# A change to a kernel

A Trainium2 kernel in raw Bass. Each change is traced through the code before it is run; then its result is given, and at the end why.

## The inputs

The reference program's inputs, by name, type and shape:

~~~text
L0_attn_x: float32 [4, 2048, 256]
L0_attn_W_in: float32 [256, 264]
L0_attn_b_in: float32 [264]
L0_attn_W_g: float32 [264, 8]
L0_attn_b_g: float32 [8]
L0_attn_W_out: float32 [264, 256]
L0_attn_b_out: float32 [256]
L0_ffn_wg: float32 [32, 256]
L0_ffn_w1: float32 [32, 256, 256]
L0_ffn_w2: float32 [32, 256, 256]
L0_ffn_w3: float32 [32, 256, 256]
L0_ffn_sw1: float32 [256, 256]
L0_ffn_sw2: float32 [256, 256]
L0_ffn_sw3: float32 [256, 256]
~~~

## The kernel

This version passes the check below. Parts that the changes do not touch are left out, as marked.

~~~python
import concourse.bass as bass
from concourse import mybir
from contextlib import ExitStack
F32 = mybir.dt.float32
F32R = mybir.dt.float32r
BF16 = mybir.dt.bfloat16
I32 = mybir.dt.int32
U32 = mybir.dt.uint32
ALU = mybir.AluOpType
ACT = mybir.ActivationFunctionType
X = mybir.AxisListType.X
P = 128
D = 256
KD = D // P
B, S = 4, 2048
N = B * S
TILES = N // P
GT = 4
GN = GT * P
GROUPS = N // GN
SD = 8
E = 32
EG = 8
KEEP_GROUPS = 4
K = 4
CAP = int(1.25 * N * K / E)
PAIR = 2 * P
PAIRS = CAP // PAIR - 1
STRIDE = CAP + PAIR
LOGIT_ROW = 64
GATE_COLS = LOGIT_ROW + E
NORM_CHUNKS = ((0,), (1,), (2, 3), (4, 5, 6, 7), (8, 9, 10, 11), (12, 13, 14, 15))
ROW = D + 1 + E
TOK = D
WCOL = D + 1
FAR = 65536.0
CHUNK = 2
CHUNKS = TILES // CHUNK
SLOTS = 4
POOL_ADDS = range(13, CHUNKS - 1, 2)
A_PAIRS = N // PAIR
EPS_LN = 1e-5
EPS_W = 1e-9
MARKER = -8.0
MARK = 8.0
SCATTERS = 16 * GT * K
NORM_STEPS = 4
ROUTE_STEPS = 32
def build(nc, x, w_in, b_in, w_g, b_g, w_out, b_out, wg, w1, w2, w3, sw1, sw2, sw3, out):
    ctx = ExitStack()
    with ctx:
        def sb(name, shape, dt=F32):
            return ctx.enter_context(nc.sbuf_tensor(name, shape, dt))
        def bank(name):
            return ctx.enter_context(nc.psum_tensor(name, [P, 512], F32))
        def sem(name):
            return ctx.enter_context(nc.semaphore(name))
        slot_rows = nc.dram_tensor("slot_rows", (E * STRIDE, ROW), F32).ap()
        y_dram = nc.dram_tensor("y_sum", (N, D), F32).ap()
# ... lines 60 to 73 left out
        before = sb("before", [P, P], BF16)
        ones = sb("ones", [P, P], BF16)
        first_row = sb("first_row", [1, E], BF16)
        first_row_f = sb("first_row_f", [P, E])
        row_limit = sb("row_limit", [P, E])
        iota_f = sb("iota_f", [P, E])
# ... lines 80 to 107 left out
        with ExitStack() as first_phase:
            def sb_first(name, shape, dt=F32R):
                return first_phase.enter_context(nc.sbuf_tensor(name, shape, dt))
# ... lines 111 to 138 left out
        def carve(parts, n):
            at[0] += n
            return scratch[0:parts, at[0] - n:at[0]]
# ... lines 142 to 159 left out
        def bank_tiles(c):
            return banks[c % len(banks)][:, :].rearrange("p (t c) -> p t c", t=CHUNK)
# ... lines 162 to 191 left out
        state_high2 = sem("state_high2")
        state_low = sem("state_low")
        h1_ready = sem("h1_ready")
        h3_ready = sem("h3_ready")
        silu_ready = sem("silu_ready")
        act_ready = sem("act_ready")
        acth_ready = sem("acth_ready")
        actl_ready = sem("actl_ready")
        down_ready = sem("down_ready")
        z_ready = sem("z_ready")
        z_stored = sem("z_stored")
# ... lines 203 to 217 left out
        count_step = sem("count_step")
        counts_ready = sem("counts_ready")
        zero_ready = sem("zero_ready")
        raw_loaded = [sem(f"raw_loaded{n}") for n in range(3)]
# ... lines 222 to 224 left out
        row_loaded = [sem(f"row_loaded{n}") for n in range(len(row_in))]
        meta_taken = sem("meta_taken")
        y_ready = sem("y_ready")
        added = [sem(f"added{n}") for n in range(PAIRS + 1)]
# ... lines 229 to 236 left out
        LOADS = 12
        def weight_view(w):
            return w.rearrange("(k p) n -> p k n", p=P)
        def raw_view(n):
            return raw[:, n, :].rearrange("p (k n) -> p k n", k=KD)
# ... lines 242 to 249 left out
        def tail_tokens(c):
            return slice(CHUNK * P * c, CHUNK * P * (c + 1))
        def tail_tiles(c):
            return slice(CHUNK * c, CHUNK * (c + 1))
        def y_buf(c):
            flat, part = y_homes[c]
            return flat[:, part * CHUNK * D:(part + 1) * CHUNK * D].rearrange("p (t c) -> p t c", t=CHUNK)
        def is_zero(v):
            return isinstance(v, int) and v <= 0
        def norm_chunk(g):
            return next(n for n, groups in enumerate(NORM_CHUNKS) if g in groups)
        def norm_cols(chunk):
            groups = NORM_CHUNKS[chunk]
            return slice(groups[0] % SLOTS * GT, (groups[-1] % SLOTS + 1) * GT)
        def norm_column(g):
            return g % SLOTS * GT
        def tile_cols(a, t):
            return a[:, :].rearrange("p (k t c) -> p k t c", k=KD, t=2)[:, :, t, :]
        def region(i):
            return slice(i * PAIR, i * PAIR + PAIR)
        def expert_loop(eng, section):
            section(0, 0, True)
            with eng.Fori(0, E // 2 - 1) as i:
                section(i * 2 + 1, 1, False)
                section(i * 2 + 2, 0, False)
            section(E - 1, 1, False)
        def next_fills(e, slot):
            return e + 1 + (slot == PAIRS - 1)
        def adds_done(e, slot):
            return 32 * e + 16 * (slot == 0)
        def adds_before(e, slot):
            return adds_done(e - (slot == 0), slot)
        class PairCounter:
            def __init__(self, eng, name):
                self.eng, self.pairs, self.fifths = eng, eng.alloc_register(name + "_pair"), \
                    eng.alloc_register(name + "_fifth")
                eng.reg_mov(self.pairs, 0)
                eng.reg_mov(self.fifths, 0)
                self.flags, self.flag = eng.alloc_register(name + "_flags"), eng.alloc_register(name + "_flag")
            def load_flags(self):
                low = self.eng.value_load(flags[0:1, 0:1], min_val=0, max_val=2 ** (E // 2) - 1)
                high = self.eng.value_load(flags[0:1, E // 2:E // 2 + 1], min_val=0, max_val=2 ** (E // 2) - 1)
                self.eng.reg_mov(self.flags, high)
                self.eng.reg_mul(self.flags, self.flags, 2 ** (E // 2))
                self.eng.reg_add(self.flags, self.flags, low)
            def next_flag(self):
                self.eng.reg_alu(self.flag, self.flags, 1, ALU.bitwise_and)
                self.eng.reg_alu(self.flags, self.flags, 1, ALU.logical_shift_right)
                return self.eng.snap(self.flag)
            def now(self):
                return self.eng.snap(self.pairs)
            def fifths_now(self):
                return self.eng.snap(self.fifths)
            def next(self, slot):
                self.eng.reg_add(self.pairs, self.pairs, 1)
                if slot == PAIRS:
                    self.eng.reg_add(self.fifths, self.fifths, 1)
        def slots(eng, count, body):
            for slot in range(PAIRS):
                body(slot)
            with eng.If(count.next_flag() > 0):
                body(PAIRS)
        @block.sync
        def _(sp):
            def load_x(g):
                if g >= SLOTS:
                    sp.wait_ge(x_loaded[g % SLOTS], 16 * (g // SLOTS))
                sp.dma_start(x_all[:, GT * g:GT * g + GT, :],
                             x_flat[GN * g:GN * g + GN, :].rearrange("(t p) c -> p t c", p=P)
                             ).then_inc(x_loaded[g % SLOTS], 16)
# ... lines 320 to 325 left out
            for n, w in enumerate((sw1, sw3, sw2)):
                sp.dma_start(raw_view(n), weight_view(w)).then_inc(raw_loaded[n], 16)
            for g in range(2, GROUPS):
                load_x(g)
            with sp.Fori(0, A_PAIRS) as q:
                sp.wait_ge(z_ready, 2 * q + 2)
                sp.dma_start(y_dram[bass.ds(q * PAIR, PAIR), :].rearrange("(t p) c -> p t c", p=P),
                             yw[:, :, :]).then_inc(z_stored, 16)
            def load_raw(e, n):
                sp.wait_ge(wh_ready, 3 * e + 1 + n)
                sp.wait_ge(wl_ready, 3 * e + 1 + n)
                sp.dma_start(raw_view(n), (w1, w3, w2)[n][bass.ds(e, 1), :, :].rearrange("a (k p) n -> p (a k) n", p=P)
                             ).then_inc(raw_loaded[n], 16)
            zeros = sp.alloc_register("sp_zeros")
            sp.reg_mov(zeros, 0)
            def store_zeros(e):
                n = sp.value_load(n_rows[0:1, bass.ds(e, 1)], min_val=0, max_val=CAP)
                stores = sp.value_load(n_zeros[0:1, bass.ds(e, 1)], min_val=1, max_val=PAIRS)
                with sp.Fori(0, stores) as j:
                    row = nc.s_assert_within(e * STRIDE + n + j * PAIR, 0, E * STRIDE - PAIR,
                                             skip_runtime_bounds_check_because="the last store starts before the "
                                             "fifth pair, or there is one store, behind at most CAP rows")
                    sp.dma_start(slot_rows[bass.ds(row, PAIR), :].rearrange("(t p) c -> p t c", p=P),
                                 zero_rows).then_inc(zeros_stored, 16)
                    sp.reg_add(zeros, zeros, 16)
            sp.wait_ge(state_low, A_PAIRS)
            sp.wait_ge(state_high2, A_PAIRS)
            sp.wait_ge(dispatch_ready, GROUPS)
            for n in range(3):
                load_raw(0, n)
            sp.wait_ge(counts_ready, 1)
            sp.wait_ge(zero_ready, 1)
            store_zeros(0)
            for n in range(SLOTS):
                sp.wait_ge(scattered[n], 16 + SCATTERS * (GROUPS // SLOTS))
            taken, transposed = sp.alloc_register("sp_taken"), sp.alloc_register("sp_transposed")
            sp.reg_mov(taken, 0)
            sp.reg_mov(transposed, A_PAIRS)
            def load_rows(e, j, buf, free=True, zeros_too=False):
                if free:
                    sp.reg_add(taken, taken, 1)
                    sp.reg_add(transposed, transposed, 1)
                this_taken, this_transposed, stored = sp.snap(taken), sp.snap(transposed), sp.snap(zeros)
                if zeros_too:
                    sp.wait_ge(zeros_stored, stored)
                if free:
                    sp.wait_ge(xt_ready, this_transposed)
                    sp.wait_ge(meta_taken, this_taken)
                sp.dma_start(row_in[buf], slot_rows[bass.ds(e * STRIDE + j * PAIR, PAIR), :]
                             .rearrange("(t p) c -> p t c", p=P)).then_inc(row_loaded[buf], 16)
            def section(e, ahead):
                fifth = sp.value_load(has_fifth[0:1, bass.ds(e, 1)], min_val=0, max_val=1)
                def next_first(buf):
                    if ahead:
                        load_rows(e + 1, 0, buf, zeros_too=True)
                    else:
                        load_rows(0, 0, buf)
                with sp.If(fifth > 0):
                    load_rows(e, PAIRS, PAIRS - 1)
                    next_first(PAIRS)
                with sp.If(fifth < 1):
                    next_first(PAIRS - 1)
                if ahead:
                    for n in range(3):
                        if ahead > 1:
                            load_raw(e + 2, n)
                            if n == 0:
                                store_zeros(e + 2)
                        load_rows(e + 1, n + 1, n)
            load_rows(0, 0, PAIRS - 1, False, zeros_too=True)
            for n in range(3):
                load_rows(0, n + 1, n, False)
# ... lines 398 to 404 left out
            for _ in range(PAIRS):
                sp.reg_add(taken, taken, 1)
                sp.reg_add(transposed, transposed, 1)
            taken_all, transposed_all = sp.snap(taken), sp.snap(transposed)
            sp.wait_ge(xt_ready, transposed_all)
            sp.wait_ge(meta_taken, taken_all)
            for c in range(CHUNKS):
                if c in POOL_ADDS:
                    sp.wait_ge(out_ready_pool, POOL_ADDS.index(c) + 1)
                else:
                    sp.wait_ge(out_ready, sum(n not in POOL_ADDS for n in range(c + 1)))
                sp.dma_start(out_flat[tail_tokens(c), :].rearrange("(t p) c -> p t c", p=P),
                             s_all[:, tail_tiles(c), :]).then_inc(out_stored, 16)
            sp.wait_ge(out_stored, 16 * CHUNKS)
        @block.gpsimd
        def _(pool):
            pool.memset(ident[:, :], 0.0).then_inc(consts_ready, 1)
            pool.memset(before[:, :], 0.0).then_inc(consts_ready, 1)
            pool.memset(ones[:, :], 1.0).then_inc(consts_ready, 1)
            pool.iota(first_row_f[:, :], [[STRIDE, E]], 0, 0, allow_small_or_imprecise_dtypes=True).then_inc(consts_ready, 1)
            pool.iota(row_limit[:, :], [[STRIDE, E]], CAP, 0, allow_small_or_imprecise_dtypes=True).then_inc(consts_ready, 1)
            pool.iota(iota_f[:, :], [[1, E]], 0, 0, allow_small_or_imprecise_dtypes=True).then_inc(consts_ready, 1)
            pool.iota(token[:, :], [[P, TILES]], 0, 1, allow_small_or_imprecise_dtypes=True).then_inc(consts_ready, 1)
            pool.wait_ge(consts_ready, 7)
            pool.affine_select(out=ident[:, :], in_=ident[:, :], compare_op=ALU.not_equal, fill=1.0, base=0,
                               pattern=[[-1, P]], channel_multiplier=1).then_inc(consts_ready, 1)
            pool.affine_select(out=before[:, :], in_=before[:, :], compare_op=ALU.is_ge, fill=1.0, base=0,
                               pattern=[[-1, P]], channel_multiplier=1).then_inc(consts_ready, 1)
            slot_bound = pool.to_reg(E * STRIDE - 1)
            token_bound = pool.to_reg(N - 1)
            def hold(sm, value):
                pool.wait_ge(sm, value)
                pool.sem_inc(held, 1)
            for n in range(SLOTS):
                pool.dma_start(primer[0:1, :], wg[n:n + 1, 0:1]).then_inc(scattered[n], 16)
                pool.wait_ge(scattered[n], 16)
            for g in range(GROUPS):
                slot = g % SLOTS
                hold(dispatch_ready, g + 1)
                for t in range(GT):
                    for k in range(K):
                        pool.indirect_dma_start(
                            slot_rows, bass.IndirectOffsetOnAxis(dest_idx[slot][:, t, k:k + 1], 0),
                            rows[slot][:, t, :], None, bounds_check=slot_bound, oob_is_err=False
                        ).then_inc(scattered[slot], 16)
            pool.wait_ge(z_stored, 16 * A_PAIRS)
            pool.dma_start(primer[0:1, :], wg[0:1, 0:1]).then_inc(added[PAIRS], 16)
            pool.dma_start(primer[1:2, :], wg[0:1, 0:1]).then_inc(added[0], 16)
            count = PairCounter(pool, "pool")
            def add_pair(slot):
                p = count.now()
                buf = slot
                for t in range(2):
                    hold(y_ready, 2 * p + t + 3)
                    pool.indirect_dma_start(
                        y_dram, bass.IndirectOffsetOnAxis(y_idx[:, buf, t:t + 1], 0), y_out[buf][:, t, :], None,
                        bounds_check=token_bound, oob_is_err=False, compute_op=ALU.add).then_inc(added[buf], 16)
                count.next(slot)
            def all_added(e):
                for slot in range(PAIRS):
                    pool.wait_ge(added[slot], adds_done(e, slot))
                pool.wait_ge(added[PAIRS], 32 * count.fifths_now() + 16)
            def section(e, w_slot, is_first):
                def body(slot):
                    if not (is_first and slot == 0):
                        add_pair(slot)
                    if slot == 0 and not is_first:
                        all_added(e)
                slots(pool, count, body)
            pool.wait_ge(counts_ready, 1)
            count.load_flags()
            expert_loop(pool, section)
            add_pair(0)
            all_added(E)
            pool.sem_inc(held, 1)
            hold(xh_ready, count.now() + (A_PAIRS + 1))
            hold(xl_ready, count.now() + (A_PAIRS + 1))
            for c in range(CHUNKS):
                pool.dma_start(y_buf(c), y_dram[tail_tokens(c), :].rearrange("(t p) c -> p t c", p=P)
                               ).then_inc(y_loaded[c], 16)
            for c in POOL_ADDS:
                pool.wait_ge(gated, c + 1)
# ... lines 487 to 489 left out
        def _(pe):
# ... lines 491 to 512 left out
            for m in range(KD):
                for j in range(KD):
                    mm(yb[:, m * SD:m * SD + SD], s_wint[:, j, m * P:m * P + P], s_wg[:, j, :], start=(j == 0), stop=False)
                mm(yb[:, m * SD:m * SD + SD], s_wint8[:, m * P:m * P + P], s_wg8, start=False, stop=True)
            for j in range(KD):
                mm(gb[0:SD, 0:1], s_wg[:, j, :], s_bin[:, j:j + 1], start=(j == 0), stop=False)
            mm(gb[0:SD, 0:1], s_wg8, b_in_state[:, :], start=False, stop=True)
            for j in range(KD):
                mm(ls[0][0:1, 0:D], s_bin[:, j:j + 1], s_wout[:, j, :], start=(j == 0), stop=False)
            mm(ls[0][0:1, 0:D], s_one, s_bout, start=False, stop=True).then_inc(setup_pe, 1)
            def transposes(rows_t):
                for k in range(KD):
                    for t in range(2):
                        last = nc.tensor.transpose(xt[:, k * PAIR + t * P:k * PAIR + t * P + P],
                                                   rows_t[:, t, k * P:k * P + P], ident[:, :])
                last.then_inc(xt_ready, 1)
            def up(p, wts, cols, between=None):
                pe.wait_ge(xh_ready, p + 1)
                pe.wait_ge(xl_ready, p + 1)
                for n, (dst, taken, made) in enumerate(((h1, silu_ready, h1_ready), (h3, act_ready, h3_ready))):
                    if not is_zero(p):
                        pe.wait_ge(taken, p)
                    for m in range(KD):
# ... lines 536 to 542 left out
                    ins.then_inc(made, 1)
                    if n == 0 and between is not None:
                        between()
            def down(p, wts, taken):
                for sm, v in taken:
                    if not is_zero(v):
                        pe.wait_ge(sm, v)
                for t in range(2):
                    pe.wait_ge(acth_ready, 2 * p + t + 1)
                    pe.wait_ge(actl_ready, 2 * p + t + 1)
                    for k in range(KD):
                        c = k * PAIR + t * P
                        dst = yb[:, t * D:t * D + D]
                        mm(dst, acth[:, c:c + P], wts[:, 4, k, :], start=(k == 0), stop=False)
                        mm(dst, acth[:, c:c + P], wts[:, 5, k, :], start=False, stop=False)
                        ins = mm(dst, actl[:, c:c + P], wts[:, 4, k, :], start=False, stop=(k == KD - 1))
                ins.then_inc(down_ready, 1)
            def positions(g):
                pe.wait_ge(chosen_ready, g + 1)
                pe.wait_ge(seen_ready, g + 1)
                if not is_zero(g):
                    pe.wait_ge(pos_taken, g)
                for t in range(GT):
                    mm(pos[:, t, :], before[:, :], chosen[:, t, :], start=True, stop=False)
                    for u in range(t):
                        mm(pos[:, t, :], ones[:, :], chosen[:, u, :], start=False, stop=False)
                    mm(pos[:, t, :], ones[:, :], seen[:, :], start=False, stop=False)
                    ins = mm(pos[:, t, :], ones[0:1, :], first_row[:, :], start=False, stop=True)
                ins.then_inc(pos_ready, 1)
            def s_inputs(p):
# ... lines 573 to 582 left out
            def add_states(p, i):
                pe.wait_ge(state_high2, p + 1)
                pe.wait_ge(state_low, p + 1)
                for t in range(2):
                    cols = slice(i * PAIR + t * P, i * PAIR + t * P + P)
                    mm(ls[t][:, 0:D], state_hl[:, cols], wo[:, :], start=False, stop=True).then_inc(ls_ready, 1)
            def transpose_tokens(p):
                pe.wait_ge(xn_ready, 2 * p + 2)
                if p > 0:
                    pe.wait_ge(xh_ready, p)
                    pe.wait_ge(xl_ready, p)
                    pe.wait_ge(lg_taken, p)
                transposes(rows[p // 2 % SLOTS][:, p % 2 * 2:p % 2 * 2 + 2, :])
            def gate_inputs(p):
                pe.wait_ge(xh_ready, p + 1)
                pe.wait_ge(xl_ready, p + 1)
                if p > 0:
                    pe.wait_ge(tanh_ready, p)
                    pe.wait_ge(gated_in, p)
                    pe.wait_ge(lt_ready, p)
                cols = region(p % 2)
                dst = gb[0:GATE_COLS, 0:PAIR]
                for k in range(KD):
# ... lines 606 to 609 left out
            def logit_transposes(p):
                pe.wait_ge(lt_ready, p + 1)
                for t in range(2):
                    last = nc.tensor.transpose(xt[:, t * E:t * E + E], logits_t[:, t * P:t * P + P], ident[0:E, 0:E])
                last.then_inc(lg_ready, 1)
            transpose_tokens(0)
            pe.wait_ge(setup_act, SETUP_ACT)
            pe.wait_ge(setup_dve, SETUP_DVE)
            gate_inputs(0)
            s_inputs(0)
            logit_transposes(0)
            pe.wait_ge(wh_ready, 3)
            pe.wait_ge(wl_ready, 3)
            for p in range(A_PAIRS):
                g, i = divmod(p, 2)
                has_next = p < A_PAIRS - 1
                if has_next:
                    transpose_tokens(p + 1)
                if p == 0:
                    pe.wait_ge(bias_moved, 16)
                add_states(p, i)
                def meanwhile():
                    if has_next:
                        gate_inputs(p + 1)
                    if p > 0:
                        down(p - 1, w_hl[1], [(z_ready, 2 * p - 2)])
                    if has_next:
                        logit_transposes(p + 1)
                    if i == 1:
                        positions(g)
                up(p, w_hl[1], region(i), meanwhile)
                if has_next:
                    s_inputs(p + 1)
            down(A_PAIRS - 1, w_hl[1], [(z_ready, 2 * A_PAIRS - 2)])
            pe.wait_ge(seen_ready, GROUPS + 1)
            mm(cnt, ones[:, :], seen[:, :], start=True, stop=True).then_inc(cnt_ready, 1)
            count = PairCounter(pe, "pe")
            def look_ahead(q, buf, fills):
                pe.wait_ge(row_loaded[buf], fills * 16)
                pe.wait_ge(xh_ready, q + A_PAIRS)
                pe.wait_ge(xl_ready, q + A_PAIRS)
                transposes(row_in[buf])
            def down_before(q, wts):
                down(q + (A_PAIRS - 1), wts, [(y_ready, q * 2)])
            look_ahead(0, PAIRS - 1, 1)
            pe.wait_ge(z_ready, 2 * A_PAIRS)
            pe.wait_ge(counts_ready, 1)
            count.load_flags()
            def section(e, w_slot, is_first):
                def body(slot):
                    q = count.now()
                    fills = count.fifths_now() + 1 if slot == PAIRS else next_fills(e, slot)
                    up(q + A_PAIRS, w_hl[w_slot], bass.ds((q % 2) * PAIR, PAIR),
                       lambda: look_ahead(q + 1, slot, fills))
                    if slot > 0:
                        down_before(q, w_hl[w_slot])
                    elif not is_first:
                        down_before(q, w_hl[1 - w_slot])
                    count.next(slot)
                pe.wait_ge(wh_ready, e * 3 + 6)
                pe.wait_ge(wl_ready, e * 3 + 6)
                slots(pe, count, body)
            expert_loop(pe, section)
            down_before(count.now(), w_hl[1])
        @block.scalar
        def _(sc):
            av = nc.scalar.activation
            n_setup = [0]
            def done(ins):
                n_setup[0] += 1
                ins.then_inc(setup_act, 1)
            sc.dma_start(s_wg, w_g[0:D, :].rearrange("(k p) c -> p k c", p=P)).then_inc(small_loaded, 16)
            sc.dma_start(s_wg8, w_g[D:D + SD, :]).then_inc(small_loaded, 16)
            sc.dma_start(s_bin, b_in[0:D].rearrange("(k p) -> p k", p=P),
                           allow_slow_non_contiguous=True).then_inc(small_loaded, 16)
            sc.dma_start(b_in_state[:, :], b_in[D:D + SD].rearrange("(p a) -> p a", a=1)).then_inc(small_loaded, 16)
            sc.dma_start(s_bg, b_g.rearrange("(p a) -> p a", a=1)).then_inc(small_loaded, 16)
            sc.dma_start(s_bout, b_out.rearrange("(a p) -> a p", a=1)).then_inc(small_loaded, 16)
            def norm_sd(chunk):
                sc.wait_ge(var_ready, chunk + 1)
                cols = norm_cols(chunk)
                av(sd[:, cols], sd[:, cols], ACT.Sqrt).then_inc(sd_ready, 1)
            def normalise(g, tiles):
                slot = g % SLOTS
                sc.wait_ge(norm_ready, norm_chunk(g) + 1)
                if g >= SLOTS:
                    sc.wait_ge(scattered[slot], g // SLOTS * SCATTERS + 16)
                for t in tiles:
                    c = norm_column(g) + t
                    av(rows[slot][:, t, 0:D], x_all[:, g * GT + t, :], ACT.Identity, bias=shift[:, c:c + 1],
                       scale=rstd[:, c:c + 1]).then_inc(xn_ready, 1)
# ... lines 701 to 718 left out
            def split_high(wts, loads, matrices=range(3)):
                for n in matrices:
                    sc.wait_ge(raw_loaded[n], loads)
                    av(wts[:, 2 * n, :, :], raw_view(n), ACT.Copy).then_inc(wh_ready, 1)
            assert n_setup[0] == SETUP_ACT
            def exps(g):
                sc.wait_ge(centred, g + 1)
                av(ex[:, :, :], ex[:, :, :], ACT.Exp).then_inc(exp_ready, 1)
            def take_s(p):
                for t in range(2):
                    sc.wait_ge(ls_ready, 2 * p + t + 1)
                    av(s_all[:, 2 * p + t, :], ls[t][:, 0:D], ACT.Copy).then_inc(ls_taken, 1)
            def take_logits_t(p):
                sc.wait_ge(gb_ready, p + 1)
                if p > 0:
                    sc.wait_ge(lg_ready, p)
                av(logits_t[:, :], gb[LOGIT_ROW:GATE_COLS, 0:PAIR], ACT.Copy).then_inc(lt_ready, 1)
            def take_logits(p):
                g, i = divmod(p, 2)
                sc.wait_ge(lg_ready, p + 1)
                if g > 0:
                    sc.wait_ge(centred, g)
                av(logits[:, 2 * i:2 * i + 2, :], xt[:, 0:2 * E].rearrange("p (t e) -> p t e", t=2), ACT.Copy
                   ).then_inc(lg_taken, 1)
            def xhigh(p, cols, wait=None):
                sc.wait_ge(xt_ready, p + 1)
                if wait is not None:
                    sc.wait_ge(*wait)
                av(xh[:, :, cols], xt[:, :].rearrange("p (k t) -> p k t", k=KD), ACT.Copy).then_inc(xh_ready, 1)
            def silu(p):
                sc.wait_ge(h1_ready, p + 1)
                if not is_zero(p):
                    sc.wait_ge(actl_ready, 2 * p)
                av(act[:, :], h1[:, :], ACT.Silu).then_inc(silu_ready, 1)
            def act_high(p):
                sc.wait_ge(act_ready, p + 1)
                if not is_zero(p):
                    sc.wait_ge(down_ready, p)
                for t in range(2):
                    av(tile_cols(acth, t), tile_cols(act, t), ACT.Copy).then_inc(acth_ready, 1)
            def take_z(p):
                sc.wait_ge(down_ready, p + 1)
                if not is_zero(p):
                    sc.wait_ge(z_stored, 16 * p)
                for t in range(2):
                    av(yw[:, t, :], yb[:, t * D:t * D + D], ACT.Copy).then_inc(z_ready, 1)
            def gates(p):
                sc.wait_ge(gb_ready, p + 1)
                if is_zero(p):
                    sc.wait_ge(wl_ready, 3)
                else:
# ... lines 770 to 775 left out
            def states_high(p, i):
                sc.wait_ge(states_ready, p + 1)
                if not is_zero(p - 1):
                    sc.wait_ge(ls_ready, 2 * p - 2)
                av(state_hl[0:SD, region(i)], states[:, region(i)], ACT.Copy).then_inc(state_high, 1)
                av(state_hl[64:64 + SD, region(i)], states[:, region(i)], ACT.Copy).then_inc(state_high2, 1)
            xhigh(0, region(0))
            split_high(w_hl[1], 16)
            sc.wait_ge(setup_dve, SETUP_DVE)
            sc.dma_start(wo[97:98, :].bitcast(F32), bias_low).then_inc(bias_moved, 16)
            take_logits_t(0)
            gates(0)
            take_logits(0)
            normalise(0, range(2, 4))
            states_high(0, 0)
            for p in range(A_PAIRS):
                g, i = divmod(p, 2)
                has_next = p < A_PAIRS - 1
                if has_next:
                    xhigh(p + 1, region(1 - i), (h3_ready, p) if p > 0 else None)
                take_s(p)
                silu(p)
                if has_next:
                    take_logits_t(p + 1)
                    gates(p + 1)
                    take_logits(p + 1)
                if i == 0:
                    exps(g)
                    if g in (0, 2, 6, 10):
                        norm_sd(norm_chunk(g + 2))
                if has_next:
                    states_high(p + 1, 1 - i)
                if g < GROUPS - 1:
                    normalise(g + 1, range(2 * i, 2 * i + 2))
                if p > 0:
                    take_z(p - 1)
                act_high(p)
            take_z(A_PAIRS - 1)
            split_high(w_hl[0], 32)
            av(warm[:, :], iota_f[0:1, 0:1], ACT.Silu)
            count = PairCounter(sc, "act")
            xhigh(A_PAIRS, region(0), (h3_ready, A_PAIRS - 1))
            sc.wait_ge(counts_ready, 1)
            count.load_flags()
            def section(e, w_slot, is_first):
                def body(slot):
                    q = count.now()
                    p = q + A_PAIRS
                    silu(p)
                    xhigh(p + 1, bass.ds(((q + 1) % 2) * PAIR, PAIR), (h3_ready, p))
                    act_high(p)
                    if slot < 3 and not (isinstance(e, int) and e == E - 1):
                        if slot == 0:
                            sc.wait_ge(down_ready, p)
                        split_high(w_hl[1 - w_slot], e * 16 + 48, (slot,))
                    count.next(slot)
                slots(sc, count, body)
            expert_loop(sc, section)
            for c in range(CHUNKS):
                sc.wait_ge(y_loaded[c], 16)
                if c >= len(banks):
                    sc.wait_ge(gated, c + 1 - len(banks))
                av(bank_tiles(c), y_buf(c), ACT.Silu).then_inc(silu_y, 1)
        @block.vector
        def _(ve):
            v = nc.vector
            n_const = [0]
            def const(ins):
                n_const[0] += 1
                ins.then_inc(dve_consts, 1)
            const(v.memset(s_one, 1.0))
            const(v.memset(wo[:, :].bitcast(F32), 0.0))
            for values, n in ((g_max, EG), (g_top, 8), (masked, E), (e_top, 8)):
                const(v.memset(values[:, :, n:n + 4], MARKER))
            const(v.memset(wgh[:, :, :].bitcast(F32), 0.0))
            const(v.memset(wgl[:, :, :].bitcast(F32), 0.0))
            const(v.memset(state_hl[0:96, :].bitcast(F32), 0.0))
            const(v.memset(state_hl[96:P, :].bitcast(F32), 1.0))
            ve.wait_ge(consts_ready, 9)
            const(v.tensor_copy(first_row[:, :], first_row_f[0:1, :]))
            assert n_const[0] == DVE_CONSTS
            v.memset(seen[:, :], 0.0).then_inc(seen_ready, 1)
            def settled(sm, value, n=0):
                ve.wait_ge(sm, value)
                v.memset(pad[:, n:n + 1], 0.0)
            def statistics(g):
                ve.wait_ge(x_loaded[g % SLOTS], g // SLOTS * 16 + 16)
                if g > 0:
                    ve.wait_ge(mean_ready, g * GT)
                for t in range(GT):
                    v.bn_stats(stats[:, t, :], x_all[:, g * GT + t, :]).then_inc(stats_ready, 1)
                settled(stats_ready, g * GT + GT, 1)
                for t in range(GT):
                    v.bn_aggr(mean_var[:, norm_column(g) + t, :], stats[:, t, :]).then_inc(mean_ready, 1)
            def variances(chunk):
                cols = norm_cols(chunk)
                ve.wait_ge(mean_ready, (NORM_CHUNKS[chunk][-1] + 1) * GT)
                v.tensor_scalar(sd[:, cols], mean_var[:, cols, 1], EPS_LN, None, ALU.add).then_inc(var_ready, 1)
            def norm_link(ins, value):
                ins.then_inc(norm_step, 1)
                ve.wait_ge(norm_step, value)
            def norm_prepare(chunk):
                half_var, rstd0, newton = s_norm if chunk < 3 else norm_scratch
                cols, done = norm_cols(chunk), chunk * NORM_STEPS
                ve.wait_ge(sd_ready, chunk + 1)
                v.tensor_scalar(half_var[:, cols], mean_var[:, cols, 1], -0.5, -0.5 * EPS_LN, ALU.mult, ALU.add)
                norm_link(v.reciprocal(rstd0[:, cols], sd[:, cols]), done + 1)
                norm_link(v.tensor_tensor(newton[:, cols], rstd0[:, cols], rstd0[:, cols], ALU.mult), done + 2)
                v.tensor_tensor(newton[:, cols], newton[:, cols], half_var[:, cols], ALU.mult).then_inc(norm_step, 1)
            def norm_finish(chunk):
                half_var, rstd0, newton = s_norm if chunk < 3 else norm_scratch
                cols, done = norm_cols(chunk), chunk * NORM_STEPS
                ve.wait_ge(norm_step, done + 3)
                if chunk > 2:
                    ve.wait_ge(xn_ready, NORM_CHUNKS[chunk][0] * GT)
                norm_link(v.scalar_tensor_tensor(rstd[:, cols], newton[:, cols], 1.5, rstd0[:, cols], ALU.add, ALU.mult),
                          done + 4)
                v.scalar_tensor_tensor(shift[:, cols], mean_var[:, cols, 0], -1.0, rstd[:, cols], ALU.mult, ALU.mult
                                       ).then_inc(norm_ready, 1)
# ... lines 895 to 897 left out
            def done(ins):
                n_setup[0] += 1
                ins.then_inc(setup_dve, 1)
            norm_prepare(0)
            norm_finish(0)
            ve.wait_ge(setup_pe, 1)
            done(v.tensor_copy(s_wint8, pb[0:SD, 0:D]))
            statistics(1)
            variances(1)
            ve.wait_ge(setup_act, 5)
            done(v.tensor_tensor(wgl[:, :, LOGIT_ROW:GATE_COLS], h1[:, 0:KD * E].rearrange("p (k e) -> p k e", k=KD),
                                 wgh[:, :, LOGIT_ROW:GATE_COLS].bitcast(F32), ALU.subtract))
            done(v.tensor_tensor(wgl[:, :, 32:40], s_win[:, :, D:D + SD], wgh[:, :, 32:40].bitcast(F32), ALU.subtract))
            done(v.tensor_tensor(wo[64:64 + SD, :], s_wout8, wo[0:SD, :].bitcast(F32), ALU.subtract))
            ve.wait_ge(setup_pe, 3)
            done(v.tensor_scalar(gate_bias[:, :], gb[0:SD, 0:1], s_bg, 0.5, ALU.add, ALU.mult))
            ve.wait_ge(setup_act, 6)
            done(v.tensor_tensor(wgl[:, :, 0:SD], yb[:, 0:KD * SD].rearrange("p (k c) -> p k c", k=KD),
                                 wgh[:, :, 0:SD].bitcast(F32), ALU.subtract))
            ve.wait_ge(setup_act, 8)
            done(v.tensor_tensor(wcl[:, :, :], h3[:, :].rearrange("p (k c) -> p k c", k=KD),
                                 wch[:, :, :].bitcast(F32), ALU.subtract))
            done(v.tensor_tensor(bias_low.bitcast(F32R), ls[0][0:1, 0:D], wo[96:97, :].bitcast(F32), ALU.subtract))
            assert n_setup[0] == SETUP_DVE
            def split_low(wts, splits, matrices=range(3)):
                for n in matrices:
                    ve.wait_ge(wh_ready, splits + n)
                    v.tensor_tensor(wts[:, 2 * n + 1, :, :], raw_view(n), wts[:, 2 * n, :, :].bitcast(F32),
                                    ALU.subtract).then_inc(wl_ready, 1)
            def xlow(p, cols, wait=None):
                ve.wait_ge(xh_ready, p + 1)
                if wait is not None:
                    ve.wait_ge(*wait)
                v.tensor_tensor(xl[:, :, cols], xt[:, :].rearrange("p (k t) -> p k t", k=KD),
                                xh[:, :, cols].bitcast(F32), ALU.subtract).then_inc(xl_ready, 1)
            def gate_act(p):
                ve.wait_ge(h3_ready, p + 1)
                ve.wait_ge(silu_ready, p + 1)
                v.tensor_tensor(act[:, :], act[:, :], h3[:, :], ALU.mult).then_inc(act_ready, 1)
            def act_low(p):
                if not is_zero(p):
                    ve.wait_ge(down_ready, p)
                for t in range(2):
                    ve.wait_ge(acth_ready, 2 * p + t + 1)
                    v.tensor_tensor(tile_cols(actl, t), tile_cols(act, t), tile_cols(acth, t).bitcast(F32),
                                    ALU.subtract).then_inc(actl_ready, 1)
            def recurrence(p, i, starts):
                ve.wait_ge(gate_ready, p + 1)
                v.scalar_tensor_tensor(omg, gb[32:32 + SD, 0:PAIR], b_in_state[:, :], omg, ALU.add, ALU.mult
                                       ).then_inc(gated_in, 1)
                if not is_zero(p):
                    ve.wait_ge(states_ready, p)
                    if not is_zero(p - 1):
                        ve.wait_ge(state_high2, p - 1)
                        ve.wait_ge(state_low, p - 1)
                ve.wait_ge(gated_in, p + 1)
                before = GN - 1 if i == 0 else PAIR - 1
                v.tensor_tensor_scan(states[:, region(i)], gate, omg, 0.0 if starts else states[:, before:before + 1],
                                     ALU.mult, ALU.add).then_inc(states_ready, 1)
            def states_low(p, i):
                ve.wait_ge(state_high, p + 1)
                v.tensor_tensor(state_hl[32:32 + SD, region(i)], states[:, region(i)],
                                state_hl[0:SD, region(i)].bitcast(F32), ALU.subtract).then_inc(state_low, 1)
            step = [0]
            def route_link(g, ins):
                step[0] += 1
                ins.then_inc(route_step, 1)
                ve.wait_ge(route_step, g * ROUTE_STEPS + step[0])
            def route_unlinked(g, ins):
                step[0] += 1
                ins.then_inc(route_step, 1)
            def over(ap, shape):
                return ap.to_broadcast(shape)
            def route_centre(g):
                assert step[0] in (0, ROUTE_STEPS), step[0]
                step[0] = 0
                ve.wait_ge(lg_taken, 2 * g + 2)
                route_link(g, v.reduce_max(top[:, :], logits[:, :, :], X))
                v.tensor_tensor(ex[:, :, :], logits[:, :, :], over(top[:, :].unsqueeze(2), [P, GT, E]), ALU.subtract
                                ).then_inc(centred, 1)
            def route_groups(g, slot):
                ve.wait_ge(exp_ready, g + 1)
                step[0] += 1
                v.reduce_max(g_max[:, :, 0:EG], ex[:, :, :].rearrange("p t (g e) -> p t g e", g=EG), X
                             ).then_inc(route_step, 1)
                ve.wait_ge(route_step, g * ROUTE_STEPS + step[0])
                v.reduce_sum(total[:, :], ex[:, :, :], X)
                for t in range(GT):
                    v.max(g_top[:, t, 0:8], g_max[:, t, 0:EG]).then_inc(route_step, 1)
                step[0] += GT
                v.tensor_copy(rows[slot][:, :, TOK], token[:, g * GT:g * GT + GT])
            def mark_best(g, marked, values, best):
                settled(route_step, g * ROUTE_STEPS + step[0])
                for t in range(GT):
                    v.match_replace(marked[:, t, :], best[:, t, :].rearrange("p (a b) -> p a b", b=4)[:, 0::2, :],
                                    values[:, t, :], MARK).then_inc(route_step, 1)
                step[0] += GT
                ve.wait_ge(route_step, g * ROUTE_STEPS + step[0])
            def route_experts(g):
                mark_best(g, g_marked, g_max, g_top)
                route_link(g, v.tensor_scalar(g_keep[:, :, :], g_marked[:, :, 0:EG], MARK, -4.0, ALU.is_lt, ALU.mult))
                route_unlinked(g, v.tensor_tensor(masked[:, :, 0:E].rearrange("p t (g e) -> p t g e", g=EG),
                                                  ex[:, :, :].rearrange("p t (g e) -> p t g e", g=EG),
                                                  over(g_keep[:, :, :].unsqueeze(3), [P, GT, EG, E // EG]), ALU.add))
            def route_chosen(g):
                settled(route_step, g * ROUTE_STEPS + step[0])
                for t in range(GT):
                    v.max(e_top[:, t, 0:8], masked[:, t, 0:E]).then_inc(route_step, 1)
                step[0] += GT
                mark_best(g, e_marked, masked, e_top)
                v.tensor_scalar(chosen[:, :, :], e_marked[:, :, 0:E], MARK, None, ALU.is_ge).then_inc(chosen_ready, 1)
            def route_weights(g, slot):
                ve.wait_ge(chosen_ready, g + 1)
                route_link(g, v.tensor_tensor(sel[:, :, :], ex[:, :, :], chosen[:, :, :], ALU.mult))
                route_link(g, v.reduce_sum(sel_sum[:, :], sel[:, :, :], X))
                route_link(g, v.scalar_tensor_tensor(sel_sum[:, :], total[:, :], EPS_W, sel_sum[:, :], ALU.mult, ALU.add))
                route_link(g, v.reciprocal(sel_sum[:, :], sel_sum[:, :]))
                v.tensor_tensor(rows[slot][:, :, WCOL:ROW], sel[:, :, :],
                                over(sel_sum[:, :].unsqueeze(2), [P, GT, E]), ALU.mult).then_inc(route_step, 1)
                step[0] += 1
            def route_place(g):
                ve.wait_ge(pos_ready, g + 1)
                route_link(g, v.tensor_tensor(dest[:, :, :], pos, over(row_limit[:, :].unsqueeze(1), [P, GT, E]),
                                              ALU.is_ge))
                v.scalar_tensor_tensor(dest[:, :, :], dest[:, :, :], FAR, pos, ALU.mult, ALU.add).then_inc(pos_taken, 1)
                with nc.allow_low_precision(reason="small whole numbers"):
                    route_unlinked(g, v.reduce_sum(seen_new[:, :], chosen[:, :, :].rearrange("p t e -> p e t"), X))
                ve.wait_ge(pos_taken, g + 1)
                route_unlinked(g, v.scalar_tensor_tensor(dest[:, :, :], dest[:, :, :], 1.0, chosen[:, :, :],
                                                         ALU.add, ALU.mult))
            def route_send(g, slot):
# ... lines 1029 to 1036 left out
                assert step[0] == ROUTE_STEPS, step[0]
            xlow(0, region(0))
            split_low(w_hl[1], 1)
            norm_prepare(1)
            norm_finish(1)
            recurrence(0, 0, True)
            statistics(2)
            states_low(0, 0)
            statistics(3)
            variances(2)
            for p in range(A_PAIRS):
                g, i = divmod(p, 2)
                slot = g % SLOTS
                has_next = p < A_PAIRS - 1
                if i == 0 and g in (3, 7, 11):
                    norm_finish(norm_chunk(g + 1))
                if has_next:
                    xlow(p + 1, region(1 - i), (h3_ready, p) if p > 0 else None)
                if i == 0:
                    route_centre(g)
# ... lines 1057 to 1062 left out
                    if g in (0, 1):
                        statistics(4 + 2 * g)
                    elif g in (5, 9):
                        statistics(g + 5)
                else:
# ... lines 1068 to 1077 left out
                    if g in (0, 1):
                        statistics(5 + 2 * g)
                    elif g in (3, 4, 7, 8):
                        statistics(g + 5)
                    elif g in (5, 9):
                        statistics(g + 6)
                    if g in (1, 5, 9):
                        variances(norm_chunk(g + 3))
                    if g in (0, 2, 6, 10):
                        norm_prepare(norm_chunk(g + 2))
                    if g == 0:
                        norm_finish(2)
            ve.wait_ge(scattered[1], 16 + SCATTERS * (GROUPS // SLOTS))
            v.memset(rows[1][:, 0:2, 0:TOK], 0.0)
            v.memset(rows[1][:, 0:2, WCOL:ROW], 0.0)
            v.memset(rows[1][:, 0:2, TOK:TOK + 1], FAR).then_inc(zero_ready, 1)
            ve.wait_ge(cnt_ready, 1)
            steps = [0]
            def count_link(ins):
                steps[0] += 1
                ins.then_inc(count_step, 1)
                ve.wait_ge(count_step, steps[0])
            count_link(v.tensor_scalar(counts, cnt, float(CAP), None, ALU.min))
            count_link(v.tensor_scalar(n_zeros_f, counts, float(PAIR), 1.0, ALU.is_lt, ALU.add))
            for m in range(2, PAIRS):
                count_link(v.tensor_scalar(n_tmp, counts, float(PAIR * m), None, ALU.is_lt))
                count_link(v.tensor_tensor(n_zeros_f, n_zeros_f, n_tmp, ALU.add))
            count_link(v.tensor_copy(n_rows[:, :], counts[0:1, :]))
            count_link(v.tensor_copy(n_zeros[:, :], n_zeros_f[0:1, :]))
            count_link(v.tensor_scalar(flags_f, counts[0:1, :], float(PAIR * PAIRS), None, ALU.is_gt))
            count_link(v.tensor_copy(has_fifth, flags_f))
            width = 1
            while width < E // 2:
                cols = E - 2 * width + 1
                count_link(v.scalar_tensor_tensor(flags_f[:, 0:cols], flags_f[:, width:width + cols], float(2 ** width),
                                                  flags_f[:, 0:cols], ALU.mult, ALU.add))
                width *= 2
            v.tensor_copy(flags[:, :], flags_f).then_inc(counts_ready, 1)
            split_low(w_hl[0], 4)
            count = PairCounter(ve, "dve")
            def take_meta(q, buf, fills):
                ve.wait_ge(row_loaded[buf], fills * 16)
                v.tensor_copy(meta[:, bass.ds(q % 4, 1), :, :].rearrange("p a t c -> p (a t) c"),
                              row_in[buf][:, :, TOK:ROW]).then_inc(meta_taken, 1)
            def take_y_before(q, e, buf, uses):
                ve.wait_ge(meta_taken, q)
                ve.wait_ge(down_ready, q + A_PAIRS)
                if not is_zero(uses):
                    ve.wait_ge(added[buf], uses)
                for t in range(2):
                    m = meta[:, bass.ds((q + 3) % 4, 1), t, :].rearrange("p a c -> p (a c)")
                    v.tensor_copy(y_idx[:, buf, t:t + 1], m[:, 0:1])
                    v.tensor_scalar(y_out[buf][:, t, :], yb[:, t * D:t * D + D], m[:, bass.ds(e + 1, 1)], None,
                                    ALU.mult).then_inc(y_ready, 1)
            ve.wait_ge(z_stored, 16 * A_PAIRS)
            v.memset(pad[:, 0:1], 0.0).then_inc(y_ready, 2)
            take_meta(0, PAIRS - 1, 1)
            xlow(A_PAIRS, region(0), (h3_ready, A_PAIRS - 1))
            ve.wait_ge(counts_ready, 1)
            count.load_flags()
            def section(e, w_slot, is_first):
                def body(slot):
                    q = count.now()
                    p = q + A_PAIRS
                    fifths = count.fifths_now()
                    take_meta(q + 1, slot, fifths + 1 if slot == PAIRS else next_fills(e, slot))
                    xlow(p + 1, bass.ds(((q + 1) % 2) * PAIR, PAIR), (h3_ready, p))
                    gate_act(p)
                    act_low(p)
                    if not (is_first and slot == 0):
                        take_y_before(q, e - 1 if slot == 0 else e, slot,
                                      fifths * 32 + 16 if slot == PAIRS else adds_before(e, slot))
                    if slot < 3 and not (isinstance(e, int) and e == E - 1):
                        if slot == 0:
                            ve.wait_ge(down_ready, p)
                        split_low(w_hl[1 - w_slot], e * 3 + 7, (slot,))
                    count.next(slot)
                slots(ve, count, body)
            expert_loop(ve, section)
            take_y_before(count.now(), E - 1, 0, adds_before(E, 0))
            for c in range(CHUNKS):
                ve.wait_ge(silu_y, c + 1)
                res = s_all[:, tail_tiles(c), :]
                v.tensor_tensor(res, bank_tiles(c), res, ALU.mult).then_inc(gated, 1)
                if c not in POOL_ADDS:
                    ve.wait_ge(gated, c + 1)
                    v.tensor_tensor(res, res, x_all[:, tail_tiles(c), :], ALU.add).then_inc(out_ready, 1)
SETUP_ACT = 8
SETUP_DVE = 8
DVE_CONSTS = 11
_INS = ["L0_attn_x", "L0_attn_W_in", "L0_attn_b_in", "L0_attn_W_g", "L0_attn_b_g", "L0_attn_W_out", "L0_attn_b_out",
        "L0_ffn_wg", "L0_ffn_w1", "L0_ffn_w2", "L0_ffn_w3", "L0_ffn_sw1", "L0_ffn_sw2", "L0_ffn_sw3"]
def kernel(**inputs):
    import numpy as np
    import concourse.bacc as bacc
    from concourse.bass_utils import run_bass_kernel_spmd
    nc = bacc.Bacc("TRN2", target_bir_lowering=False, num_devices=1)
    arrays, args = {}, []
    for name in _INS:
        a = np.ascontiguousarray(inputs[name])
        arrays[name] = a
        args.append(nc.dram_tensor(name, a.shape, mybir.dt.from_np(a.dtype), kind="ExternalInput").ap())
    out = nc.dram_tensor("out", (B, S, D), F32, kind="ExternalOutput").ap()
# ... lines 1181 to 1184 left out
~~~

## The check

Each version is built for the chip and then run in the instruction-level simulator with its race detector on. The run must end, and the outputs must be finite and agree with the reference within bounds. A version can fail by a data race, a semaphore race, a deadlock, NaN or inf, wrong values, a read of memory that it has not written, or a refusal by the build. The simulator fills memory that was never written with NaN and refuses most reads of bytes that still belong to an earlier tile. The race detector takes semaphore waits and drains, with what follows from them, as order. Queue order serves between TensorE's matmuls and transposes, except in the row-tile case below; on another engine it does not order a compute instruction's write after an earlier compute instruction's read, whatever the distance. It also counts as data races, when nothing orders them, two engines on one PSUM bank and 32-partition quadrant, reads included; two matmuls from different row tiles of one tiling mode into one bank and quadrant; and two Pool instructions in which different Q7 cores both read or both write the same 16 partitions, the cores being counted from each operand's start partition. A wait on an engine's compute instruction covers its earlier compute instructions. Most reads of SBUF or PSUM bytes last written under another tensor's name are refused, padding included.

## Change 1, to the kernel above

~~~diff
--- before.py
+++ after.py
@@ -442,6 +442,12 @@
                 slot = g % SLOTS
                 hold(dispatch_ready, g + 1)
                 for t in range(GT):
+                    if t == 1:
+                        hold(actl_ready, 2 * (2 * g + 2))
+                    elif t == 2 and g < GROUPS - 1:
+                        hold(h3_ready, 2 * g + 3)
+                    elif t == 3 and g < GROUPS - 1:
+                        hold(actl_ready, 2 * (2 * g + 3))
                     for k in range(K):
                         pool.indirect_dma_start(
                             slot_rows, bass.IndirectOffsetOnAxis(dest_idx[slot][:, t, k:k + 1], 0),
@@ -651,10 +657,10 @@
                 transposes(row_in[buf])
             def down_before(q, wts):
                 down(q + (A_PAIRS - 1), wts, [(y_ready, q * 2)])
+            pe.wait_ge(counts_ready, 1)
+            count.load_flags()
             look_ahead(0, PAIRS - 1, 1)
             pe.wait_ge(z_ready, 2 * A_PAIRS)
-            pe.wait_ge(counts_ready, 1)
-            count.load_flags()
             def section(e, w_slot, is_first):
                 def body(slot):
                     q = count.now()
@@ -814,9 +820,9 @@
             split_high(w_hl[0], 32)
             av(warm[:, :], iota_f[0:1, 0:1], ACT.Silu)
             count = PairCounter(sc, "act")
-            xhigh(A_PAIRS, region(0), (h3_ready, A_PAIRS - 1))
             sc.wait_ge(counts_ready, 1)
             count.load_flags()
+            xhigh(A_PAIRS, region(0), (h3_ready, A_PAIRS - 1))
             def section(e, w_slot, is_first):
                 def body(slot):
                     q = count.now()
@@ -935,8 +941,6 @@
                 ve.wait_ge(silu_ready, p + 1)
                 v.tensor_tensor(act[:, :], act[:, :], h3[:, :], ALU.mult).then_inc(act_ready, 1)
             def act_low(p):
-                if not is_zero(p):
-                    ve.wait_ge(down_ready, p)
                 for t in range(2):
                     ve.wait_ge(acth_ready, 2 * p + t + 1)
                     v.tensor_tensor(tile_cols(actl, t), tile_cols(act, t), tile_cols(acth, t).bitcast(F32),
@@ -949,7 +953,6 @@
                     ve.wait_ge(states_ready, p)
                     if not is_zero(p - 1):
                         ve.wait_ge(state_high2, p - 1)
-                        ve.wait_ge(state_low, p - 1)
                 ve.wait_ge(gated_in, p + 1)
                 before = GN - 1 if i == 0 else PAIR - 1
                 v.tensor_tensor_scan(states[:, region(i)], gate, omg, 0.0 if starts else states[:, before:before + 1],
@@ -1120,7 +1123,6 @@
                 v.tensor_copy(meta[:, bass.ds(q % 4, 1), :, :].rearrange("p a t c -> p (a t) c"),
                               row_in[buf][:, :, TOK:ROW]).then_inc(meta_taken, 1)
             def take_y_before(q, e, buf, uses):
-                ve.wait_ge(meta_taken, q)
                 ve.wait_ge(down_ready, q + A_PAIRS)
                 if not is_zero(uses):
                     ve.wait_ge(added[buf], uses)
@@ -1131,10 +1133,10 @@
                                     ALU.mult).then_inc(y_ready, 1)
             ve.wait_ge(z_stored, 16 * A_PAIRS)
             v.memset(pad[:, 0:1], 0.0).then_inc(y_ready, 2)
+            ve.wait_ge(counts_ready, 1)
+            count.load_flags()
             take_meta(0, PAIRS - 1, 1)
             xlow(A_PAIRS, region(0), (h3_ready, A_PAIRS - 1))
-            ve.wait_ge(counts_ready, 1)
-            count.load_flags()
             def section(e, w_slot, is_first):
                 def body(slot):
                     q = count.now()
~~~

### Trace

1. The diff in order.
 - Pool dispatch loop: three `hold`s between tiles, on `actl_ready`, `h3_ready`, `actl_ready`.
 - TensorE: `counts_ready` wait and `load_flags` move ahead of `look_ahead(0, ...)`, which writes `xt`.
 - ScalarE: the same pair moves ahead of `xhigh(A_PAIRS, ...)`.
 - VectorE `act_low`: `down_ready >= p` removed, guarding `actl`.
 - VectorE `recurrence`: `state_low >= p - 1` removed, guarding `states`.
 - VectorE `take_y_before`: `meta_taken >= q` removed, guarding `meta`.
 - VectorE: `counts_ready` and `load_flags` move ahead of `take_meta(0, ...)` and `xlow(A_PAIRS, ...)`.

2. Hold values. N=8192, TILES=64, GROUPS=16, A_PAIRS=32. `act_low(p)` brings `actl_ready` to 2p+2, and `up(p)` brings `h3_ready` to p+1.
 - g=0: 4 (pair 1), 3 (pair 2), 6 (pair 2).
 - g=7: 32 (pair 15), 17 (pair 16), 34 (pair 16).
 - g=14: 60, 31, 62.
 - g=15: only 64 (pair 31); the guards skip the other two.
 Phase one produces 64 and 32, so no value needs the expert phase. Each semaphore has one incrementing engine, so a wait cannot be met by foreign increments.

3. Can the holds close a cycle through slot reuse? `normalise(g+1)` runs at p=2g and 2g+1 and needs the scatters of group g-3, whose last hold needs pair 2(g-3)+2 = 2g-4. At p=6, `normalise(4)` needs group 0, hence pair 2. At p=28, `normalise(15)` needs group 11, hence pair 24. ScalarE issued `act_high` for those pairs four iterations earlier, and `act_low` needs nothing later from ScalarE. `route_send` is partly left out; nothing printed adds a return edge. After the loop VectorE waits for `scattered[1]`, whose last group is 13, needing pair 28. SP waits for all scatters, group 15 needing pair 31, already in VectorE's loop. No cycle appears.

4. Does delaying a scatter expose `rows` to an overwrite? `normalise` waits `scattered[slot], g // SLOTS * SCATTERS + 16`, the full total of all 16 DMAs per earlier group plus the primer. The Trainium skill's DMA page states that only the full count means landed; this wait is full. VectorE's `rows` writes follow `exp_ready`, behind that ScalarE work.

5. Moved flag loads. `counts_ready` is raised by VectorE after `cnt_ready`, which TensorE issues before the moved wait, and after `scattered[1]`. Its chain contains no `xt_ready` 33, `xh_ready` 33 or `row_loaded`. VectorE's own increment precedes its moved wait. ScalarE's `split_high(w_hl[0], 32)` needs `raw_loaded`; SP issues those loads before its own `counts_ready` wait. `flags` is written before `counts_ready`. These moves only delay work.

6. Is `actl` rewritten under `down(p-1)`? `act_low(p)` still waits `acth_ready, 2 * p + t + 1`. ScalarE produces 2p+1 after `sc.wait_ge(down_ready, p)` in `act_high(p)`. At p=1: `acth_ready` 3 implies `down_ready` 1. At p=31 the pair is 63 and 31, and in the expert phase p is nonzero with the same lines. Order is kept transitively.

7. Is the scan's write to `states[:, region(i)]` ordered after the VectorE read in `states_low(p-2)`? Queue order does not serve. The scan directly follows `ve.wait_ge(gated_in, p + 1)`, met by the preceding `scalar_tensor_tensor` on VectorE. That wait covers earlier VectorE instructions, and `states_low(p-2)` must be earlier in the stream, or the former wait would have blocked VectorE on itself. ScalarE's read stays guarded by `state_high2`. For p=2 the value is 3, after `states_low(0)`. Covered.

8. Is `meta[(q+3) % 4]` read before `take_meta(q-1)` lands? The skill's VectorE page warns that same-engine read-after-write needs a semaphore. `down_ready, q + A_PAIRS` comes from `down(q+31)`, which waits `actl_ready` 2(q+31)+2, raised by `act_low` in body q-1. `take_meta(q-1)` is issued before that. At q=1: `down_ready` 33 needs `actl_ready` 66, from body 0, after `take_meta(0)`. At the tail, `down_before(count.now(), ...)` gives the same chain.

9. Reuse of `meta` slots: `take_meta(q+1)` overwrites what body q-2 read. In body q-1, `act_low` waits `acth_ready`, behind `act_ready` from that body's `gate_act`, later than those reads. That order never used the removed wait.

10. Every removed wait is implied by a remaining one, and the added ones close no cycle. The riskiest access is the `meta` read, closed by `ve.wait_ge(down_ready, q + A_PAIRS)` through `actl_ready`; next is the group 15 hold at 64, met by pair 31. The forecast is a pass.

Verdict before the run: it passes the check (chance of passing: 91 in 100).

### Result

The version passed the check. It also gave the right result on a Trainium2 chip.

## Why change 1 passed

A near version failed with a data race:

~~~text
RaceCondition: Single-core race (core 0)
WRITE(first_row_f) without proper synchronization with prior op WRITE(first_row_f) which is Pool instruction #35, but this WRITE is only synchronized with Pool instructions through #14.
Prior Instruction I-709 :  PL Iota out=[dt.float32@first_row_f_set:[[32, 128], [1, 32]]] pattern=[[1536, 32]] base=0 channel_multiplier=0 
Current Instruction I-710 :  PL Iota out=[dt.float32@first_row_f_set:[[32, 128], [1, 32]]] pattern=[[1536, 32]] base=0 channel_multiplier=0 
~~~

From that version to this one (the hunks that bear on the fault; 6 others are left out):

~~~diff
--- before.py
+++ after.py
@@ -443,8 +443,11 @@
                 hold(dispatch_ready, g + 1)
                 for t in range(GT):
+                    if t == 1:
+                        hold(actl_ready, 2 * (2 * g + 2))
+                    elif t == 2 and g < GROUPS - 1:
+                        hold(h3_ready, 2 * g + 3)
+                    elif t == 3 and g < GROUPS - 1:
+                        hold(actl_ready, 2 * (2 * g + 3))
                     for k in range(K):
-                        if g > 0:
-                            for _ in range(2):
-                                pool.iota(first_row_f[:, :], [[STRIDE, E]], 0, 0, allow_small_or_imprecise_dtypes=True)
                         pool.indirect_dma_start(
                             slot_rows, bass.IndirectOffsetOnAxis(dest_idx[slot][:, t, k:k + 1], 0),
~~~

The version holds because each removed wait is implied by one that stays. The riskiest is `ve.wait_ge(meta_taken, q)`, which ordered `take_meta`'s write before the read of `m`. The kept line `ve.wait_ge(down_ready, q + A_PAIRS)` covers it: `down(q + 31)` waits `actl_ready` up to 2(q + 31) + 2, which the previous body's `act_low` raises after `take_meta(q - 1)` was issued, and by the check's rule a wait on an engine's compute instruction covers its earlier compute instructions. `act_low` is covered by `acth_ready` behind ScalarE's `down_ready`, and the scan by `gated_in`.

The added holds name events of pairs up to 2g + 2, which need no scatter of group g, so nothing circles.

The near version paced the Pool queue with two bare `pool.iota(first_row_f[:, :], ...)` before each scatter from g = 1. None increments a semaphore or waits for the one before. The message names two such writes, I-709 and I-710, with the second synchronized only through Pool instruction #14 and the prior one being #35. The deciding rule is the check's, shown in the message: queue order alone does not order two Pool writes. Here the pacing is done by `hold`, a wait plus `pool.sem_inc(held, 1)`, which writes no tensor, so that race has no place to occur.

The trace in hindsight. Steps 2, 3 and 6 to 8 decided it: the hold values lie within phase one, and the kept waits imply the removed ones. Recounted: 4, 3, 6 at g = 0; 32, 17, 34 at g = 7; 60, 31, 62 at g = 14; 64 at g = 15, equal to 2 · 31 + 2; `down_ready` 33 needs `actl_ready` 66. Step 3 rested partly on left-out `route_send`; the pass settles that no cycle closes in the simulated run. The chip run gave the right result.

To carry over. When a same-engine wait is removed, find a kept wait whose chain leads back to a later compute instruction of that engine; when a Pool queue is paced, check that the pacing instructions do not write one tensor repeatedly without a wait.
